# A change to a kernel

A Trainium2 kernel in raw Bass. Each change is traced through the code before it is run; then its result is given, and at the end why.

## The inputs

From the reference program:

~~~python
kernel_name = 'mk_gnn_preln_d2_gnn_r32_d6fd5d'
~~~

The reference program's inputs, by name, type and shape:

~~~text
x: float32 [256, 512]
src: int32 [4352]
dst: int32 [4352]
edge_attr_20: float32 [4352, 20]
edge_attr_4: float32 [4352, 4]
edge_weight: float32 [4352]
L0_gnn_weight: float32 [512, 512]
L0_gnn_bias: float32 [512]
L1_gnn_w_in2f_s: float32 [128, 32]
L1_gnn_w_in2f_v: float32 [128, 32]
L1_gnn_W1: float32 [20, 32]
L1_gnn_b1: float32 [32]
L1_gnn_W2: float32 [32, 192]
L1_gnn_b2: float32 [192]
L1_gnn_w_f2o1_s: float32 [64, 128]
L1_gnn_w_f2o1_v: float32 [64, 128]
L1_gnn_w_f2o2_s: float32 [128, 128]
L1_gnn_w_f2o2_v: float32 [128, 128]
~~~

## The kernel

This version passes the check below.

~~~python
import concourse.bass as bass
from concourse import mybir
from contextlib import ExitStack
def gnn_preln_kernel(nc, x, idx, dst_row, f_t, yr, w0, bias0, w1, w2, b2, w_in, w_o1s, w_o1vt, w_o2s, w_o2v,
                     eye, ident_iota, out):
    fp32 = mybir.dt.float32
    fp32r = mybir.dt.float32r
    bf16 = mybir.dt.bfloat16
    i32 = mybir.dt.int32
    ALU = mybir.AluOpType
    ACT = mybir.ActivationFunctionType
    P = 128
    N, D = x.shape
    NH = N // P
    KD = D // P
    T = dst_row.shape[1] // P
    E = T * P
    TG = 4
    NG = (T + TG - 1) // TG
    F = w1.shape[1] // TG
    B = w_in.shape[0]
    C = 4 * F
    S = 8
    KF = f_t.shape[0]
    RG = 3
    RW = 4
    POOL_FILTERS = (0, 1, 3, 4)
    LATE = NG - 1
    WARM = 8
    PT = T - 7
    LN_EPS = 1e-5
    IS3 = 3.0 ** -0.5
    SB = B ** -0.5
    SF = (2 * F) ** -0.5
    def tiles(g):
        return min(TG, T - TG * g)
    ctx = ExitStack()
    with ctx:
        def sb(name, shape, dt=fp32):
            return ctx.enter_context(nc.sbuf_tensor(name, shape, dt))
        def sem(name):
            return ctx.enter_context(nc.semaphore(name))
        x_sb = sb("x_sb", [P, NH, D])
        idx_sb = sb("idx_sb", [P, 2 * T + N], i32)
        dst_bc = sb("dst_bc", [P, E], i32)
        f_sb = sb("f_sb", [KF, NG * P])
        yr_sb = sb("yr_sb", [P, T, 5])
        w0_sb = sb("w0_sb", [P, KD, D])
        b0_sb = sb("b0_sb", [P, D])
        w1_sb = sb("w1_sb", [KF, P])
        w2_sb = sb("w2_sb", [P, 2 * P])
        w2_hi = sb("w2_hi", [P, 2 * P], fp32r)
        w2_lo = sb("w2_lo", [P, 2 * P], fp32r)
        b2_sb = sb("b2_sb", [96, P])
        win_sb = sb("win_sb", [B, 2 * F])
        o1s_sb = sb("o1s_sb", [2 * F, B])
        o1vt_sb = sb("o1vt_sb", [B, P])
        o2s_sb = sb("o2s_sb", [B, B])
        o2v_sb = sb("o2v_sb", [B, B])
        id_iota = sb("id_iota", [P, P + NH])
        id_sb, iota_c = id_iota[:, 0:P], id_iota[:, P:P + NH]
        eye_sb = sb("eye_sb", [P, NH, N], bf16)
        idf = sb("idf", [P, 2 * T])
        iota_r = sb("iota_r", [P, N], bf16)
        idb = sb("idb", [P, P], bf16)
        dst_b = sb("dst_b", [P, E], bf16)
        Os = sb("Os", [P, T, N], bf16)
        onehot_dst = sb("onehot_dst", [P, T * N], bf16)
        Od = onehot_dst[:, :].rearrange("p (t n) -> p t n", t=T)
        OdT = onehot_dst[:, :].rearrange("p (a e) -> p a e", a=NH)
        OsR = sb("OsR", [P, RG, TG, N], fp32r)
        st6 = sb("st6", [P, NH, 6])
        mv1 = sb("mv1", [P, NH, 2])
        h1 = sb("h1", [P, NH, D])
        h1T = sb("h1T", [P, NH, KD, P])
        xb = sb("xb", [P, NH, D])
        ve = sb("ve", [P, NH])
        neghalf = sb("neghalf", [P, 2 * NH])
        CI = sb("CI", [P, NH, N], bf16)
        A = sb("A", [P, NH, N], fp32r)
        deg = sb("deg", [P, 2 * NH])
        scales = sb("scales", [P, 2 * NH])
        dinv, s1 = scales[:, 0:NH], scales[:, NH:2 * NH]
        hW_hi = sb("hW_hi", [P, NH, D], fp32r)
        hW_lo = sb("hW_lo", [P, NH, D], fp32r)
        x1 = sb("x1", [P, NH, D])
        xsum = sb("xsum", [P, NH])
        sq = sb("sq", [P, NH])
        h2, h2T = h1, h1T
        ve2 = sb("ve2", [P, NH])
        s2 = sb("s2", [P, NH])
        Hr = sb("Hr", [P, NH, C])
        Hp = [sb(f"Hp{i}", [P, NH, C], bf16) for i in range(3)]
        za = sb("za", [P, NG * P])
        hX = sb("hX", [P, NG * P], fp32r)
        hY = sb("hY", [P, NG * P], fp32r)
        ones = sb("ones", [96, P], bf16)
        b2r = sb("b2r", [64, P])
        b2p = sb("b2p", [96, P], bf16)
        y = sb("y", [P, T, 4])
        Wsb = w0_sb
        warmup = sb("warmup", [P, 512], bf16)
        WY = sb("WY", [P, T, S * F])
        late = dst_bc[:].bitcast(fp32)
        M = late[:, 0:RG * TG * S * F].rearrange("p (o b t n) -> p o b t n", o=RG, b=2, t=TG)
        tmp = late[:, RG * TG * S * F:RG * TG * (S + 3) * F].rearrange("p (o t n) -> p o t n", o=RG, t=TG)
        Mh = sb("Mh", [P, RG, 2, TG, 4 * F], fp32r)
        Ml = sb("Ml", [P, RG, 2, TG, 4 * F], fp32r)
        aggT = sb("aggT", [P, 2, N])
        wc_sb = sb("wc_sb", [P, B])
        ta, te, te2, os1T = (za[:, i * N:(i + 1) * N] for i in range(4))
        o_sb = x_sb
        warm = sb("warm", [P, 1])
        bank = [ctx.enter_context(nc.psum_tensor(f"bank{i}", [P, 512], fp32)) for i in range(8)]
        bT = bank[2][:, :].bitcast(bf16)
        (d_x, d_idx, d_dst, d_f, d_yr, d_w0, d_b0, d_w1, d_w2, d_b2, d_win, d_o1s, d_o1v, d_o2s, d_o2v, d_id,
         d_eye, d_out) = [sem("dma_" + n) for n in
                         "x idx dst f yr w0 b0 w1 w2 b2 win o1s o1v o2s o2v id eye out".split()]
        names = ("half warmup idf idb st mv1 ve h1 tp1 h1T hW "
                 "onehot onehot_p adj CI CT A degve scales hW_hi hW_lo L0 xb x1 "
                 "h2 neg_h2 tp2 h2T sq ve2 s2 H Hp0 Hr Hp1 Hp2 "
                 "z zabs zexp zln hT hhi hXlo hYlo w2hi w2lo ones b2r b2p W Wsb "
                 "y WYp WYd dstb OdT OsR "
                 "G part prod MA MB MhA MhB MlA MlB MlA_late MlB_late scat "
                 "scatA aggA aggT wc wcs o1 os1 ta te tl rl os1T fin os2 ov o")
        q = {n: sem("s_" + n) for n in names.split()}
        zb = (bank[2], bank[3], bank[7])
        gbank = (bank[0], bank[1], bank[7])
        fbank = [bank[i] for i in (3, 2, 0, 1, 3, 2, 3, 2, 3)]
        def weighted(g):
            own = [i for i in range(NG) if (i in POOL_FILTERS) == (g in POOL_FILTERS)]
            return q["WYp" if g in POOL_FILTERS else "WYd"], own.index(g) + 1
        def weight_filters(eng, wait_ge, g):
            t0, n = TG * g, tiles(g)
            w = Wsb[:, g % RW, 0:n * P].rearrange("p (t k f) -> p t k f", t=n, k=4)
            wy = WY[:, t0:t0 + n, :].rearrange("p t (k f) -> p t k f", k=S)
            yv = y[:, t0:t0 + n, 1:4].unsqueeze(3).broadcast_to((P, n, 3, F))
            y0 = y[:, t0:t0 + n, 0:1].unsqueeze(3).broadcast_to((P, n, 2, F))
            wait_ge(q["Wsb"], g + 1)
            wait_ge(q["y"], 1)
            eng.tensor_tensor(wy[:, :, 0:8:4, :], w[:, :, 0:2, :], y0, ALU.mult)
            eng.tensor_tensor(wy[:, :, 1:4, :], w[:, :, 2:3, :].broadcast_to((P, n, 3, F)), yv, ALU.mult)
            eng.tensor_tensor(wy[:, :, 5:8, :], w[:, :, 3:4, :].broadcast_to((P, n, 3, F)), yv,
                              ALU.mult).then_inc(weighted(g)[0], 1)
        block = ctx.enter_context(nc.Block())
        @block.sync
        def _(sp):
            sp.dma_start(idx_sb[:], idx).then_inc(d_idx, 16)
            sp.dma_start(w1_sb[:], w1).then_inc(d_w1, 16)
            sp.dma_start(x_sb[:, :, :], x.rearrange("(a p) d -> p a d", p=P)).then_inc(d_x, 16)
            sp.dma_start(w0_sb[:, :, :], w0.rearrange("(k p) n -> p k n", p=P)).then_inc(d_w0, 16)
            sp.dma_start(b0_sb[:], bias0.broadcast_to((P, D))).then_inc(d_b0, 16)
            sp.dma_start(win_sb[:], w_in).then_inc(d_win, 16)
            sp.dma_start(o1s_sb[:], w_o1s).then_inc(d_o1s, 16)
            sp.dma_start(dst_bc[:], dst_row.broadcast_to((P, E))).then_inc(d_dst, 16)
            sp.dma_start(o1vt_sb[:], w_o1vt).then_inc(d_o1v, 16)
            sp.dma_start(o2s_sb[:], w_o2s).then_inc(d_o2s, 16)
            sp.dma_start(o2v_sb[:], w_o2v).then_inc(d_o2v, 16)
            for a in range(NH):
                sp.wait_ge(q["ov"], a + 1)
                sp.dma_start(out[a * P:(a + 1) * P, B:], o_sb[:, a, B:]).then_inc(d_out, 16)
            sp.wait_ge(d_out, 16 * (NH + 1))
        @block.scalar
        def _(act):
            act.dma_start(f_sb[:], f_t).then_inc(d_f, 16)
            act.dma_start(id_iota[:], ident_iota).then_inc(d_id, 16)
            act.dma_start(w2_sb[:], w2).then_inc(d_w2, 16)
            act.dma_start(b2_sb[:], b2).then_inc(d_b2, 16)
            act.dma_start(yr_sb[:, :, :], yr).then_inc(d_yr, 16)
            act.dma_start(eye_sb[:, :, :], eye).then_inc(d_eye, 16)
            nc.scalar.preload_act_table_set("natural_log_exp_and_others")
            def absolute(c):
                lo, hi = 512 * c, min(512 * (c + 1), NG * P)
                act.wait_ge(q["z"], c + 1)
                nc.scalar.activation(za[:, lo:hi], zb[c][:, 0:hi - lo], ACT.Abs).then_inc(q["zabs"], 1)
            absolute(0)
            for a in range(NH):
                act.wait_ge(q["tp1"], a + 1)
                nc.scalar.activation(h1T[:, a, :, :], bank[(6, 1)[a]][:, :], ACT.Copy).then_inc(q["h1T"], 1)
            absolute(1)
            absolute(2)
            act.wait_ge(d_w2, 16)
            nc.scalar.activation(w2_hi[:], w2_sb[:], ACT.Copy).then_inc(q["w2hi"], 1)
            act.wait_ge(q["zabs"], 3)
            nc.scalar.activation(za[:], za[:], ACT.Exp, scale=-1.0).then_inc(q["zexp"], 1)
            act.wait_ge(q["zexp"], 1)
            act.wait_ge(q["half"], 1)
            nc.scalar.activation(za[:], za[:], ACT.Ln, bias=warm[:, 0:1], scale=0.5).then_inc(q["zln"], 1)
            act.wait_ge(q["hT"], 3)
            nc.scalar.activation(hX[0:64, :], za[0:64, :], ACT.Copy).then_inc(q["hhi"], 1)
            nc.scalar.activation(hY[64:128, :], za[64:128, :], ACT.Copy).then_inc(q["hhi"], 1)
            act.wait_ge(d_dst, 16)
            nc.scalar.activation(dst_b[:], dst_bc[:], ACT.Copy).then_inc(q["dstb"], 1)
            def scatter_onehots(g):
                t0, n = TG * g, tiles(g)
                act.wait_ge(q["onehot"], 2 * min(t0 + n, PT))
                if t0 + n > PT:
                    act.wait_ge(q["onehot_p"], 2 * (t0 + n - PT))
                if g >= RG:
                    act.wait_ge(q["scat"], g - RG + 1)
                nc.scalar.activation(OsR[:, g % RG, 0:n, :], Os[:, t0:t0 + n, :], ACT.Copy).then_inc(q["OsR"], 1)
            scatter_onehots(0)
            scatter_onehots(1)
            def filters_out(g):
                act.wait_ge(q["W"], g + 1)
                if g == 0:
                    act.wait_ge(q["hW"], NH)
                if g >= RW:
                    act.wait_ge(*weighted(g - RW))
                n = tiles(g)
                nc.scalar.activation(Wsb[:, g % RW, 0:n * P], fbank[g][:, 0:n * P], ACT.Copy).then_inc(q["Wsb"], 1)
            act.wait_ge(q["scales"], 1)
            for a in range(NH):
                act.wait_ge(q["hW"], a + 1)
                nc.scalar.activation(hW_hi[:, a, :], bank[a][:, :], ACT.Copy, scale=s1[:, a:a + 1]).then_inc(q["hW_hi"], 1)
            filters_out(0)
            act.wait_ge(q["x1"], 1)
            nc.scalar.activation(h2[:, 0, :], x1[:, 0, :], ACT.Identity, bias=xsum[:, 0:1],
                                 scale=-float(D)).then_inc(q["neg_h2"], 1)
            for a in range(NH):
                act.wait_ge(q[("neg_h2", "h2")[a]], 1)
                if a > 0:
                    act.wait_ge(q["sq"], a)
                nc.scalar.activation(za[:, 0:D], h2[:, a, :], ACT.Square, accum_out=sq[:, a:a + 1]).then_inc(q["sq"], 1)
            for g in range(1, 5):
                filters_out(g)
            scatter_onehots(2)
            filters_out(5)
            for g in range(NG):
                n = tiles(g)
                o = g % RG
                act.wait_ge(q["MB"], g + 1)
                if g >= RG:
                    act.wait_ge(q["scat"], g - RG + 1)
                nc.scalar.activation(Mh[:, o, 1, 0:n, :], M[:, o, 1, 0:n, :], ACT.Copy).then_inc(q["MhB"], 1)
                act.wait_ge(q["MA"], g + 1)
                nc.scalar.activation(Mh[:, o, 0, 0:n, :], M[:, o, 0, 0:n, :], ACT.Copy).then_inc(q["MhA"], 1)
                if g == 1:
                    act.wait_ge(q["wc"], 1)
                    nc.scalar.activation(wc_sb[:], bank[6][:, 0:B], ACT.Copy, scale=SF * SB).then_inc(q["wcs"], 1)
                if RG <= g + 1 < NG:
                    scatter_onehots(g + 1)
                if g in (0, 1, 3):
                    filters_out({0: 6, 1: 7, 3: 8}[g])
            act.wait_ge(q["scat"], NG)
            nc.scalar.activation(aggT[:, 1, :], bank[5][:, 0:N], ACT.Copy).then_inc(q["aggT"], 1)
            act.wait_ge(q["os1"], 1)
            nc.scalar.activation(ta[:], bank[2][:, 0:N], ACT.Abs, scale=SF).then_inc(q["ta"], 1)
            act.wait_ge(q["ta"], 1)
            nc.scalar.activation(te[:], ta[:], ACT.Exp, scale=-1.0).then_inc(q["te"], 1)
            act.wait_ge(q["te"], 1)
            nc.scalar.activation(ta[:], te[:], ACT.Ln, bias=warm[:, 0:1], scale=0.5).then_inc(q["tl"], 1)
            act.wait_ge(q["o"], NH)
            act.dma_start(out.rearrange("(a p) d -> p a d", p=P)[:, :, 0:B], o_sb[:, :, 0:B]).then_inc(d_out, 16)
        @block.gpsimd
        def _(pool):
            nc.gpsimd.memset(warm[:], 0.5).then_inc(q["half"], 1)
            nc.gpsimd.memset(neghalf[:], -0.5).then_inc(q["half"], 1)
            nc.gpsimd.memset(ones[:], 1.0).then_inc(q["ones"], 1)
            pool.wait_ge(q["idf"], 2)
            for t in range(PT, T):
                nc.gpsimd.tensor_scalar(Os[:, t, :], iota_r[:], idf[:, t:t + 1], None, ALU.is_equal).then_inc(q["onehot_p"], 1)
                nc.gpsimd.tensor_scalar(Od[:, t, :], iota_r[:], idf[:, T + t:T + t + 1], None,
                                        ALU.is_equal).then_inc(q["onehot_p"], 1)
            pool.wait_ge(d_b2, 16)
            nc.gpsimd.tensor_copy(b2p[:], b2_sb[:]).then_inc(q["b2p"], 1)
            pool.wait_ge(q["b2p"], 1)
            nc.gpsimd.tensor_tensor(b2r[:], b2_sb[0:64, :], b2p[0:64, :], ALU.subtract).then_inc(q["b2r"], 1)
            pool.wait_ge(q["b2r"], 1)
            nc.gpsimd.tensor_copy(b2p[0:64, :], b2r[:]).then_inc(q["b2p"], 1)
            pool.wait_ge(q["b2p"], 2)
            nc.gpsimd.tensor_tensor(b2p[0:32, :], b2r[0:32, :], b2p[0:32, :], ALU.subtract).then_inc(q["b2p"], 1)
            pool.wait_ge(q["b2p"], 3)
            pool.wait_ge(q["hhi"], 2)
            nc.gpsimd.tensor_tensor(hY[0:64, :], za[64:128, :], hY[64:128, :].bitcast(fp32),
                                    ALU.subtract).then_inc(q["hYlo"], 1)
            pool.wait_ge(q["hYlo"], 1)
            pool.wait_ge(q["degve"], 1)
            pool.wait_ge(q["half"], 2)
            nc.gpsimd.tensor_tensor(scales[:], deg[:], neghalf[:], ALU.pow).then_inc(q["scales"], 1)
            pool.wait_ge(d_b0, 16)
            pool.wait_ge(d_x, 16)
            nc.gpsimd.tensor_tensor(xb[:, :, :], x_sb[:, :, :], b0_sb[:].unsqueeze(1).broadcast_to((P, NH, D)),
                                    ALU.add).then_inc(q["xb"], 1)
            pool.wait_ge(d_yr, 16)
            nc.gpsimd.tensor_tensor(y[:, :, :], yr_sb[:, :, 0:4], yr_sb[:, :, 4:5].broadcast_to((P, T, 4)),
                                    ALU.mult).then_inc(q["y"], 1)
            weight_filters(nc.gpsimd, pool.wait_ge, 0)
            pool.wait_ge(q["sq"], NH)
            nc.gpsimd.tensor_scalar(ve2[:], sq[:], B / D, LN_EPS * D * D * B, ALU.mult, ALU.add).then_inc(q["ve2"], 1)
            pool.wait_ge(q["ve2"], 1)
            nc.gpsimd.tensor_tensor(s2[:], ve2[:], neghalf[:, 0:NH], ALU.pow).then_inc(q["s2"], 1)
            weight_filters(nc.gpsimd, pool.wait_ge, 1)
            weight_filters(nc.gpsimd, pool.wait_ge, 3)
            weight_filters(nc.gpsimd, pool.wait_ge, 4)
            for g in range(LATE):
                n = tiles(g)
                o = g % RG
                pool.wait_ge(q["MhB"], g + 1)
                if g >= RG:
                    pool.wait_ge(q["scat"], g - RG + 1)
                nc.gpsimd.tensor_tensor(Ml[:, o, 1, 0:n, :], M[:, o, 1, 0:n, :], Mh[:, o, 1, 0:n, :].bitcast(fp32),
                                        ALU.subtract).then_inc(q["MlB"], 1)
                if g < LATE - 1:
                    pool.wait_ge(q["MhA"], g + 1)
                    nc.gpsimd.tensor_tensor(Ml[:, o, 0, 0:n, :], M[:, o, 0, 0:n, :], Mh[:, o, 0, 0:n, :].bitcast(fp32),
                                            ALU.subtract).then_inc(q["MlA"], 1)
        @block.vector
        def _(dve):
            def onehots(t0, t1):
                for t in range(t0, t1):
                    nc.vector.tensor_scalar(Os[:, t, :], iota_r[:], idf[:, t:t + 1], None, ALU.is_equal).then_inc(q["onehot"], 1)
                    nc.vector.tensor_scalar(Od[:, t, :], iota_r[:], idf[:, T + t:T + t + 1], None,
                                            ALU.is_equal).then_inc(q["onehot"], 1)
            nc.vector.memset(warmup[:], 0.0).then_inc(q["warmup"], 1)
            dve.wait_ge(d_idx, 16)
            nc.vector.tensor_copy(iota_r[:], idx_sb[:, 2 * T:]).then_inc(q["idf"], 1)
            nc.vector.tensor_copy(idf[:], idx_sb[:, 0:2 * T]).then_inc(q["idf"], 1)
            dve.wait_ge(q["idf"], 2)
            onehots(0, 6)
            dve.wait_ge(d_x, 16)
            for a in range(NH):
                nc.vector.bn_stats(st6[:, a, :], x_sb[:, a, :]).then_inc(q["st"], 1)
                dve.wait_ge(q["st"], a + 1)
                nc.vector.bn_aggr(mv1[:, a, :], st6[:, a, :]).then_inc(q["mv1"], 1)
                dve.wait_ge(q["mv1"], a + 1)
                nc.vector.tensor_scalar(h1[:, a, :], x_sb[:, a, :], mv1[:, a, 0:1], 0.0, ALU.subtract,
                                        ALU.max).then_inc(q["h1"], 1)
            nc.vector.tensor_scalar(ve[:], mv1[:, :, 1], LN_EPS, None, ALU.add).then_inc(q["ve"], 1)
            onehots(6, 16)
            dve.wait_ge(d_id, 16)
            nc.vector.tensor_copy(idb[:], id_sb).then_inc(q["idb"], 1)
            dve.wait_ge(q["w2hi"], 1)
            nc.vector.tensor_tensor(w2_lo[:], w2_sb[:], w2_hi[:].bitcast(fp32), ALU.subtract).then_inc(q["w2lo"], 1)
            dve.wait_ge(d_o1s, 16)
            nc.vector.tensor_scalar(o1s_sb[F:2 * F, :], o1s_sb[F:2 * F, :], IS3, None, ALU.mult).then_inc(q["o1"], 1)
            dve.wait_ge(q["zln"], 1)
            for c in range(3):
                lo, hi = 512 * c, min(512 * (c + 1), NG * P)
                nc.vector.scalar_tensor_tensor(za[:, lo:hi], zb[c][:, 0:hi - lo], 0.0, za[:, lo:hi],
                                               ALU.max, ALU.add).then_inc(q["hT"], 1)
            onehots(16, PT)
            dve.wait_ge(q["adj"], 1)
            dve.wait_ge(d_eye, 16)
            for a in range(NH):
                nc.vector.scalar_tensor_tensor(CI[:, a, :], bank[4 + a][:, 0:N], 1.0, eye_sb[:, a, :], ALU.min,
                                               ALU.add).then_inc(q["CI"], 1)
            dve.wait_ge(q["CT"], 1)
            for a in range(NH):
                dve.wait_ge(q["CI"], a + 1)
                nc.vector.scalar_tensor_tensor(A[:, a, :], bT[:, a * N:(a + 1) * N], 0.0, CI[:, a, :], ALU.add,
                                               ALU.max, accum_out=deg[:, a:a + 1]).then_inc(q["A"], 1)
            dve.wait_ge(q["A"], NH)
            dve.wait_ge(q["ve"], 1)
            nc.vector.tensor_tensor(deg[:, NH:2 * NH], deg[:, 0:NH], ve[:], ALU.mult).then_inc(q["degve"], 1)
            def node_onehots(a, c):
                lo, hi = c * E // 2, (c + 1) * E // 2
                nc.vector.tensor_scalar(OdT[:, a, lo:hi], dst_b[:, lo:hi], iota_c[:, a:a + 1], None,
                                        ALU.is_equal).then_inc(q["OdT"], 1)
            dve.wait_ge(q["hhi"], 1)
            nc.vector.tensor_tensor(hX[64:128, :], za[0:64, :], hX[0:64, :].bitcast(fp32), ALU.subtract).then_inc(q["hXlo"], 1)
            dve.wait_ge(q["dstb"], 1)
            node_onehots(0, 0)
            for a in range(NH):
                dve.wait_ge(q["hW_hi"], a + 1)
                nc.vector.scalar_tensor_tensor(hW_lo[:, a, :], bank[a][:, :], s1[:, a:a + 1],
                                               hW_hi[:, a, :].bitcast(fp32), ALU.mult, ALU.subtract).then_inc(q["hW_lo"], 1)
            node_onehots(1, 0)
            dve.wait_ge(q["xb"], 1)
            for a in range(NH):
                dve.wait_ge(q["L0"], a + 1)
                nc.vector.scalar_tensor_tensor(x1[:, a, :], bank[4 + a][:, :], dinv[:, a:a + 1], xb[:, a, :], ALU.mult,
                                               ALU.add, accum_out=xsum[:, a:a + 1]).then_inc(q["x1"], 1)
            dve.wait_ge(q["x1"], 2)
            nc.vector.tensor_scalar(h2[:, 1, :], x1[:, 1, :], float(D), xsum[:, 1:2], ALU.mult,
                                    ALU.subtract).then_inc(q["h2"], 1)
            for a in range(NH):
                dve.wait_ge(q["tp2"], a + 1)
                nc.vector.tensor_scalar(h2T[:, a, :, :], bank[6 + a][:, :].rearrange("p (k n) -> p k n", k=KD),
                                        (-1.0, 1.0)[a], 0.0, ALU.mult, ALU.max).then_inc(q["h2T"], 1)
            node_onehots(0, 1)
            dve.wait_ge(q["s2"], 1)
            def high(a):
                dve.wait_ge(q["H"], a + 1)
                nc.vector.tensor_scalar(Hp[0][:, a, :], bank[6 + a][:, 0:C], s2[:, a:a + 1], None,
                                        ALU.mult).then_inc(q["Hp0"], 1)
            def rest(a):
                dve.wait_ge(q["Hp0"], a + 1)
                nc.vector.scalar_tensor_tensor(Hr[:, a, :], bank[6 + a][:, 0:C], s2[:, a:a + 1], Hp[0][:, a, :], ALU.mult,
                                               ALU.subtract).then_inc(q["Hr"], 1)
            def middle(a):
                dve.wait_ge(q["Hr"], a + 1)
                nc.vector.tensor_copy(Hp[1][:, a, :], Hr[:, a, :]).then_inc(q["Hp1"], 1)
            def low(a):
                dve.wait_ge(q["Hp1"], a + 1)
                nc.vector.tensor_tensor(Hp[2][:, a, :], Hr[:, a, :], Hp[1][:, a, :], ALU.subtract).then_inc(q["Hp2"], 1)
            high(0)
            rest(0)
            high(1)
            middle(0)
            rest(1)
            low(0)
            middle(1)
            low(1)
            weight_filters(nc.vector, dve.wait_ge, 2)
            for g in range(NG):
                t0, n, o = TG * g, tiles(g), g % RG
                G = gbank[o][:, 0:n * C].rearrange("p (t c f) -> p t c f", t=n, c=4)
                wy = WY[:, t0:t0 + n, :].rearrange("p t (k f) -> p t k f", k=S)
                mA, mB = (M[:, o, b, 0:n, :].rearrange("p t (k f) -> p t k f", k=4) for b in range(2))
                tc = tmp[:, o, 0:n, :].rearrange("p t (c f) -> p t c f", c=3)
                dve.wait_ge(q["G"], g + 1)
                dve.wait_ge(*weighted(g))
                if g >= RG:
                    dve.wait_ge(q["MlA"], g - RG + 1)
                sn = G[:, :, 0:1, :]
                nc.vector.tensor_tensor(mB[:, :, 0:4:2, :], sn.broadcast_to((P, n, 2, F)), wy[:, :, 2:4, :], ALU.mult)
                nc.vector.tensor_tensor(mB[:, :, 1:4:2, :], G[:, :, 2:4, :], wy[:, :, 4:5, :].broadcast_to((P, n, 2, F)),
                                        ALU.mult).then_inc(q["MB"], 1)
                nc.vector.tensor_tensor(tc, G[:, :, 1:4, :], wy[:, :, 5:8, :], ALU.mult).then_inc(q["part"], 1)
                nc.vector.tensor_tensor(mA[:, :, 0:4:2, :], sn.broadcast_to((P, n, 2, F)), wy[:, :, 0:2, :], ALU.mult)
                nc.vector.tensor_tensor(mA[:, :, 3, :], G[:, :, 1, :], wy[:, :, 4, :], ALU.mult).then_inc(q["prod"], 1)
                dve.wait_ge(q["part"], g + 1)
                nc.vector.tensor_reduce(mA[:, :, 1, :], tc.rearrange("p t c f -> p t f c"), mybir.AxisListType.X,
                                        ALU.add).then_inc(q["MA"], 1)
                if g == 0:
                    node_onehots(1, 1)
                elif g <= 4:
                    weight_filters(nc.vector, dve.wait_ge, g + 4)
            for g, b, rounded, left in ((LATE - 1, 0, "MhA", "MlA_late"), (LATE, 0, "MhA", "MlA_late"),
                                        (LATE, 1, "MhB", "MlB_late")):
                o, n = g % RG, tiles(g)
                dve.wait_ge(q[rounded], g + 1)
                nc.vector.tensor_tensor(Ml[:, o, b, 0:n, :], M[:, o, b, 0:n, :], Mh[:, o, b, 0:n, :].bitcast(fp32),
                                        ALU.subtract).then_inc(q[left], 1)
            dve.wait_ge(q["scatA"], 1)
            nc.vector.tensor_copy(aggT[:, 0, :], bank[4][:, 0:N]).then_inc(q["aggA"], 1)
            dve.wait_ge(q["ta"], 1)
            nc.vector.tensor_scalar(te2[:], bank[2][:, 0:N], SF, 0.0, ALU.mult, ALU.max).then_inc(q["rl"], 1)
            for a in range(NH):
                dve.wait_ge(q["fin"], a + 1)
                ov = o_sb[:, a, B:].rearrange("p (d c) -> p c d", c=3)
                xv = x1[:, a, B:].rearrange("p (d c) -> p c d", c=3)
                xz = bank[a][:, 0:2 * B].rearrange("p (c d) -> p c d", c=2)
                nc.vector.tensor_tensor(ov[:, 0:3:2, :], xz, xv[:, 0:3:2, :], ALU.add)
                nc.vector.tensor_tensor(ov[:, 1, :], bank[6 + a][:, 0:B], xv[:, 1, :], ALU.add).then_inc(q["ov"], 1)
                if a == 0:
                    dve.wait_ge(q["tl"], 1)
                    dve.wait_ge(q["rl"], 1)
                    nc.vector.tensor_tensor(os1T[:], te2[:], ta[:], ALU.add).then_inc(q["os1T"], 1)
            for a in range(NH):
                dve.wait_ge(q["os2"], a + 1)
                nc.vector.scalar_tensor_tensor(o_sb[:, a, 0:B], bank[2 + a][:, 0:B], SB, x1[:, a, 0:B], ALU.mult,
                                               ALU.add).then_inc(q["o"], 1)
        @block.tensor
        def _(pe):
            pe.wait_ge(q["warmup"], 1)
            for _ in range(WARM):
                nc.tensor.matmul(bank[0][:, :], warmup[:, 0:P], warmup[:], start=True, stop=True)
            def adjacency(ts):
                for t in ts:
                    if t < PT:
                        pe.wait_ge(q["onehot"], 2 * t + 2)
                    else:
                        pe.wait_ge(q["onehot_p"], 2 * (t - PT) + 2)
                    for a in range(NH):
                        last = nc.tensor.matmul(bank[4 + a][:, 0:N], Os[:, t, a * P:(a + 1) * P], Od[:, t, :],
                                                start=(t == 0), stop=(t == PT - 1))
                if t == PT - 1:
                    last.then_inc(q["adj"], 1)
            adjacency(range(0, 3))
            pe.wait_ge(d_f, 16)
            pe.wait_ge(d_w1, 16)
            def hidden(c):
                lo, hi = 512 * c, min(512 * (c + 1), NG * P)
                nc.tensor.matmul(zb[c][:, 0:hi - lo], w1_sb[:], f_sb[:, lo:hi], start=True, stop=True).then_inc(q["z"], 1)
            hidden(0)
            hidden(1)
            pe.wait_ge(d_id, 16)
            for a in range(NH):
                pe.wait_ge(q["h1"], a + 1)
                for k in range(KD):
                    last = nc.tensor.transpose(bank[(6, 1)[a]][:, k * P:(k + 1) * P], h1[:, a, k * P:(k + 1) * P], id_sb)
                last.then_inc(q["tp1"], 1)
                if a == 0:
                    adjacency(range(3, 5))
            hidden(2)
            pe.wait_ge(d_w0, 16)
            def first_layer(a, k0, k1):
                pe.wait_ge(q["h1T"], a + 1)
                for k in range(k0, k1):
                    last = nc.tensor.matmul(bank[a][:, :], h1T[:, a, k, :], w0_sb[:, k, :], start=(k == 0), stop=(k == KD - 1))
                if k1 == KD:
                    last.then_inc(q["hW"], 1)
            def filters(g):
                n = tiles(g)
                if g == 0:
                    pe.wait_ge(q["hXlo"], 1)
                    pe.wait_ge(q["hYlo"], 1)
                    pe.wait_ge(q["w2lo"], 1)
                    pe.wait_ge(q["b2p"], 3)
                    pe.wait_ge(q["ones"], 1)
                if g == 1:
                    pe.wait_ge(q["A"], NH)
                before = [i for i in range(g) if fbank[i] is fbank[g]]
                if before:
                    pe.wait_ge(q["Wsb"], before[-1] + 1)
                ps = fbank[g][:, 0:n * P]
                nc.tensor.matmul(ps, ones[:], b2p[:].unsqueeze(1).broadcast_to((96, n, P)), start=True, stop=False)
                for i, stack in enumerate((hX, hY)[0:n // 2]):
                    for part in (w2_hi, w2_lo):
                        last = nc.tensor.matmul(ps[:, 2 * P * i:2 * P * (i + 1)], stack[:, g * P:(g + 1) * P], part[:],
                                                start=False, stop=(2 * i + 2 == n and part is w2_lo))
                last.then_inc(q["W"], 1)
            first_layer(0, 0, KD)
            adjacency([5, *range(PT, T - 3), *range(6, 16), T - 3, T - 2, *range(16, 22), T - 1,
                       *range(22, PT)])
            first_layer(1, 0, 1)
            pe.wait_ge(q["idb"], 1)
            pe.wait_ge(q["CI"], NH)
            for a in range(NH):
                for b in range(NH):
                    last = nc.tensor.transpose(bT[:, a * N + b * P:a * N + (b + 1) * P], CI[:, b, a * P:(a + 1) * P], idb[:])
            last.then_inc(q["CT"], 1)
            first_layer(1, 1, KD)
            filters(0)
            for p, (part, ready) in enumerate(((hW_hi, "hW_hi"), (hW_lo, "hW_lo"))):
                for b in range(NH):
                    pe.wait_ge(q[ready], b + 1)
                    for a in range(NH):
                        last = nc.tensor.matmul(bank[4 + a][:, :], A[:, b, a * P:(a + 1) * P], part[:, b, :],
                                                start=(b == 0 and p == 0), stop=(b == NH - 1 and p == 1))
                        if b == NH - 1 and p == 1:
                            last.then_inc(q["L0"], 1)
            filters(1)
            filters(2)
            def transposes(a):
                pe.wait_ge(q[("neg_h2", "h2")[a]], 1)
                for k in range(4):
                    src = h2[:, a, 0:B] if k == 0 else h2[:, a, B:].rearrange("p (b c) -> p c b", c=3)[:, k - 1, :]
                    last = nc.tensor.transpose(bank[6 + a][:, k * P:(k + 1) * P], src, id_sb)
                last.then_inc(q["tp2"], 1)
            def node_channels(a):
                pe.wait_ge(q["h2T"], a + 1)
                for k in range(4):
                    w = win_sb[:, 0:F] if k == 0 else win_sb[:, F:2 * F]
                    last = nc.tensor.matmul(bank[6 + a][:, k * F:(k + 1) * F], h2T[:, a, k, :], w, start=True, stop=True)
                last.then_inc(q["H"], 1)
            transposes(0)
            transposes(1)
            filters(3)
            pe.wait_ge(d_win, 16)
            node_channels(0)
            node_channels(1)
            filters(4)
            filters(5)
            def gather(g):
                if g == 0:
                    pe.wait_ge(q["OdT"], NH)
                    pe.wait_ge(q["Hp2"], NH)
                if (TG * g + tiles(g)) * P > E // 2:
                    pe.wait_ge(q["OdT"], 2 * NH)
                if gbank[g % RG] in fbank:
                    pe.wait_ge(q["Wsb"], max(i for i in range(NG) if fbank[i] is gbank[g % RG]) + 1)
                if g >= RG:
                    pe.wait_ge(q["prod"], g - RG + 1)
                for j in range(tiles(g)):
                    t = TG * g + j
                    for a in range(NH):
                        for i in range(3):
                            last = nc.tensor.matmul(gbank[g % RG][:, j * C:(j + 1) * C], OdT[:, a, t * P:(t + 1) * P],
                                                    Hp[i][:, a, :], start=(a == 0 and i == 0), stop=(a == NH - 1 and i == 2))
                last.then_inc(q["G"], 1)
            def scatter(g):
                pe.wait_ge(q["OsR"], g + 1)
                for b in (1, 0) if g < LATE else (0, 1):
                    if g == LATE:
                        pe.wait_ge(q[("MlA_late", "MlB_late")[b]], 2 - b)
                    elif (g, b) == (LATE - 1, 0):
                        pe.wait_ge(q["MlA_late"], 1)
                    else:
                        pe.wait_ge(q[("MlA", "MlB")[b]], g + 1)
                    for j in range(tiles(g)):
                        t = TG * g + j
                        for part in (Mh, Ml):
                            last = nc.tensor.matmul(bank[4 + b][:, 0:N], part[:, g % RG, b, j, :], OsR[:, g % RG, j, :],
                                                    start=(t == 0 and part is Mh), stop=(t == T - 1 and part is Ml))
                    if g == LATE and b == 0:
                        last.then_inc(q["scatA"], 1)
                last.then_inc(q["scat"], 1)
            LAG = 2
            for g in range(NG + LAG):
                if g < NG:
                    gather(g)
                    if g in (0, 1, 3):
                        filters({0: 6, 1: 7, 3: 8}[g])
                if g == LAG:
                    pe.wait_ge(d_o1v, 16)
                    pe.wait_ge(d_o2v, 16)
                    nc.tensor.matmul(bank[6][:, 0:B], o1vt_sb[:], o2v_sb[:], start=True, stop=True).then_inc(q["wc"], 1)
                if g >= LAG:
                    scatter(g - LAG)
            pe.wait_ge(q["aggA"], 1)
            pe.wait_ge(q["o1"], 1)
            nc.tensor.matmul(bank[2][:, 0:N], o1s_sb[:], aggT[0:64, 0, :], start=True, stop=True).then_inc(q["os1"], 1)
            pe.wait_ge(q["aggT"], 1)
            pe.wait_ge(q["wcs"], 1)
            pe.wait_ge(d_o2s, 16)
            for a in range(NH):
                n = slice(a * P, (a + 1) * P)
                nc.tensor.matmul(bank[a][:, 0:B], aggT[64:128, 0, n], wc_sb[64:128, :], start=True, stop=True)
                nc.tensor.matmul(bank[a][:, B:2 * B], aggT[64:128, 1, n], wc_sb[64:128, :], start=True, stop=True)
                nc.tensor.matmul(bank[6 + a][:, 0:B], aggT[0:64, 1, n], wc_sb[0:64, :], start=True,
                                 stop=True).then_inc(q["fin"], 1)
            pe.wait_ge(q["os1T"], 1)
            for a in range(NH):
                n = slice(a * P, (a + 1) * P)
                nc.tensor.matmul(bank[2 + a][:, 0:B], os1T[:, n], o2s_sb[:], start=True, stop=True).then_inc(q["os2"], 1)
def kernel(x, src, dst, edge_attr_20, edge_attr_4, edge_weight, L0_gnn_weight, L0_gnn_bias, L1_gnn_w_in2f_s,
           L1_gnn_w_in2f_v, L1_gnn_W1, L1_gnn_b1, L1_gnn_W2, L1_gnn_b2, L1_gnn_w_f2o1_s, L1_gnn_w_f2o1_v,
           L1_gnn_w_f2o2_s, L1_gnn_w_f2o2_v):
    import ml_dtypes
    import numpy as np
    import concourse.bacc as bacc
    from concourse.bass_utils import run_bass_kernel_spmd
    g = {k: np.asarray(v) for k, v in locals().items() if isinstance(v, object) and hasattr(v, "shape")}
    P, TG = 128, 4
    E, R = g["edge_attr_20"].shape
    F = g["L1_gnn_W1"].shape[1]
    T = E // P
    NG = -(-T // TG)
    N = g["x"].shape[0]
    def edges_on_partitions(a):
        return np.ascontiguousarray(np.moveaxis(a.reshape(T, P, *a.shape[1:]), 0, 1))
    f = np.zeros((TG, R + 1, NG, P), np.float32)
    tiled = g["edge_attr_20"].reshape(T, P, R)
    for t in range(T):
        f[t % TG, :R, t // TG] = tiled[t].T
    f[:, R] = 1.0
    w1 = np.zeros((TG, R + 1, TG, F), np.float32)
    w2 = np.zeros((2, 2, F, 2, 4, F), np.float32)
    order = [0, 3, 2, 1]
    w2k = g["L1_gnn_W2"].reshape(F, F, 6).transpose(0, 2, 1)[:, order]
    b2k = g["L1_gnn_b2"].reshape(F, 6).T[order].reshape(-1)
    for j in range(TG):
        w1[j, :R, j] = g["L1_gnn_W1"]
        w1[j, R, j] = g["L1_gnn_b1"]
        w2[:, j % 2, :, j % 2] = w2k
    b2 = np.zeros((96, 4 * F), np.float32)
    b2[0::32] = b2k
    bf = ml_dtypes.bfloat16
    eye = np.zeros((P, N // P, N), bf)
    for a in range(N // P):
        eye[:, a, a * P:(a + 1) * P] = np.eye(P, dtype=bf)
    o1v_t = np.ascontiguousarray(g["L1_gnn_w_f2o1_v"].T)
    arrays = {
        "x": g["x"],
        "idx": np.concatenate([edges_on_partitions(g["src"]), edges_on_partitions(g["dst"]),
                               np.broadcast_to(np.arange(N, dtype=g["src"].dtype), (P, N))], 1),
        "dst_row": g["dst"].reshape(1, E),
        "f_t": f.reshape(TG * (R + 1), NG * P),
        "yr": np.concatenate([edges_on_partitions(g["edge_attr_4"]), edges_on_partitions(g["edge_weight"])[..., None]], 2),
        "w0": g["L0_gnn_weight"],
        "bias0": g["L0_gnn_bias"].reshape(1, -1),
        "w1": w1.reshape(TG * (R + 1), TG * F),
        "w2": w2.reshape(4 * F, 8 * F),
        "b2": b2,
        "w_in": np.concatenate([g["L1_gnn_w_in2f_s"], g["L1_gnn_w_in2f_v"]], 1),
        "w_o1s": g["L1_gnn_w_f2o1_s"],
        "w_o1vt": np.concatenate([o1v_t, o1v_t], 1),
        "w_o2s": g["L1_gnn_w_f2o2_s"],
        "w_o2v": g["L1_gnn_w_f2o2_v"],
        "eye": eye,
        "ident_iota": np.concatenate([np.eye(P, dtype=np.float32), np.arange(N, dtype=np.float32).reshape(N // P, P).T], 1),
    }
    arrays = {k: np.ascontiguousarray(v) for k, v in arrays.items()}
    nc = bacc.Bacc("TRN2", target_bir_lowering=False, num_devices=1)
    args = [nc.dram_tensor(k, v.shape, mybir.dt.from_np(v.dtype), kind="ExternalInput").ap() for k, v in arrays.items()]
    out = nc.dram_tensor("out", g["x"].shape, mybir.dt.float32, kind="ExternalOutput").ap()
    gnn_preln_kernel(nc, *args, out)
    r = run_bass_kernel_spmd(nc, [arrays], core_ids=[0])
    return r.results[0]["out"]
~~~

## The check

Each version is built for the chip and then run in the instruction-level simulator with its race detector on. The run must end, and the outputs must be finite and agree with the reference within bounds. A version can fail by a data race, a semaphore race, a deadlock, NaN or inf, wrong values, a read of memory that it has not written, or a refusal by the build. The simulator fills memory that was never written with NaN and refuses most reads of bytes that still belong to an earlier tile.

## Change 1, to the kernel above

~~~diff
--- before.py
+++ after.py
@@ -24,6 +24,7 @@
     KF = f_t.shape[0]
     RG = 3
     RW = 4
+    RY = 6
     POOL_FILTERS = (0, 1, 3, 4)
     LATE = NG - 1
     WARM = 8
@@ -63,11 +64,9 @@
         idf = sb("idf", [P, 2 * T])
         iota_r = sb("iota_r", [P, N], bf16)
         idb = sb("idb", [P, P], bf16)
-        dst_b = sb("dst_b", [P, E], bf16)
         Os = sb("Os", [P, T, N], bf16)
-        onehot_dst = sb("onehot_dst", [P, T * N], bf16)
-        Od = onehot_dst[:, :].rearrange("p (t n) -> p t n", t=T)
-        OdT = onehot_dst[:, :].rearrange("p (a e) -> p a e", a=NH)
+        OdT = sb("OdT", [P, NH, E])
+        Od = OdT[:, 0, :].bitcast(bf16).rearrange("p (t n) -> p t n", t=T)
         OsR = sb("OsR", [P, RG, TG, N], fp32r)
         st6 = sb("st6", [P, NH, 6])
         mv1 = sb("mv1", [P, NH, 2])
@@ -89,8 +88,7 @@
         h2, h2T = h1, h1T
         ve2 = sb("ve2", [P, NH])
         s2 = sb("s2", [P, NH])
-        Hr = sb("Hr", [P, NH, C])
-        Hp = [sb(f"Hp{i}", [P, NH, C], bf16) for i in range(3)]
+        H = sb("H", [P, NH, C])
         za = sb("za", [P, NG * P])
         hX = sb("hX", [P, NG * P], fp32r)
         hY = sb("hY", [P, NG * P], fp32r)
@@ -100,7 +98,7 @@
         y = sb("y", [P, T, 4])
         Wsb = w0_sb
         warmup = sb("warmup", [P, 512], bf16)
-        WY = sb("WY", [P, T, S * F])
+        WY = sb("WY", [P, RY, TG, S * F])
         late = dst_bc[:].bitcast(fp32)
         M = late[:, 0:RG * TG * S * F].rearrange("p (o b t n) -> p o b t n", o=RG, b=2, t=TG)
         tmp = late[:, RG * TG * S * F:RG * TG * (S + 3) * F].rearrange("p (o t n) -> p o t n", o=RG, t=TG)
@@ -118,9 +116,9 @@
                          "x idx dst f yr w0 b0 w1 w2 b2 win o1s o1v o2s o2v id eye out".split()]
         names = ("half warmup idf idb st mv1 ve h1 tp1 h1T hW "
                  "onehot onehot_p adj CI CT A degve scales hW_hi hW_lo L0 xb x1 "
-                 "h2 neg_h2 tp2 h2T sq ve2 s2 H Hp0 Hr Hp1 Hp2 "
+                 "h2 neg_h2 tp2 h2T sq ve2 s2 H Hs "
                  "z zabs zexp zln hT hhi hXlo hYlo w2hi w2lo ones b2r b2p W Wsb "
-                 "y WYp WYd dstb OdT OsR "
+                 "y WYp WYd OdT OsR "
                  "G part prod MA MB MhA MhB MlA MlB MlA_late MlB_late scat "
                  "scatA aggA aggT wc wcs o1 os1 ta te tl rl os1T fin os2 ov o")
         q = {n: sem("s_" + n) for n in names.split()}
@@ -133,7 +131,7 @@
         def weight_filters(eng, wait_ge, g):
             t0, n = TG * g, tiles(g)
             w = Wsb[:, g % RW, 0:n * P].rearrange("p (t k f) -> p t k f", t=n, k=4)
-            wy = WY[:, t0:t0 + n, :].rearrange("p t (k f) -> p t k f", k=S)
+            wy = WY[:, g % RY, 0:n, :].rearrange("p t (k f) -> p t k f", k=S)
             yv = y[:, t0:t0 + n, 1:4].unsqueeze(3).broadcast_to((P, n, 3, F))
             y0 = y[:, t0:t0 + n, 0:1].unsqueeze(3).broadcast_to((P, n, 2, F))
             wait_ge(q["Wsb"], g + 1)
@@ -189,8 +187,6 @@
             act.wait_ge(q["hT"], 3)
             nc.scalar.activation(hX[0:64, :], za[0:64, :], ACT.Copy).then_inc(q["hhi"], 1)
             nc.scalar.activation(hY[64:128, :], za[64:128, :], ACT.Copy).then_inc(q["hhi"], 1)
-            act.wait_ge(d_dst, 16)
-            nc.scalar.activation(dst_b[:], dst_bc[:], ACT.Copy).then_inc(q["dstb"], 1)
             def scatter_onehots(g):
                 t0, n = TG * g, tiles(g)
                 act.wait_ge(q["onehot"], 2 * min(t0 + n, PT))
@@ -222,8 +218,13 @@
                 if a > 0:
                     act.wait_ge(q["sq"], a)
                 nc.scalar.activation(za[:, 0:D], h2[:, a, :], ACT.Square, accum_out=sq[:, a:a + 1]).then_inc(q["sq"], 1)
-            for g in range(1, 5):
+            for g in range(1, 4):
                 filters_out(g)
+            act.wait_ge(q["s2"], 1)
+            for a in range(NH):
+                act.wait_ge(q["H"], a + 1)
+                nc.scalar.activation(H[:, a, :], bank[6 + a][:, 0:C], ACT.Copy, scale=s2[:, a:a + 1]).then_inc(q["Hs"], 1)
+            filters_out(4)
             scatter_onehots(2)
             filters_out(5)
             for g in range(NG):
@@ -355,11 +356,11 @@
             nc.vector.tensor_tensor(deg[:, NH:2 * NH], deg[:, 0:NH], ve[:], ALU.mult).then_inc(q["degve"], 1)
             def node_onehots(a, c):
                 lo, hi = c * E // 2, (c + 1) * E // 2
-                nc.vector.tensor_scalar(OdT[:, a, lo:hi], dst_b[:, lo:hi], iota_c[:, a:a + 1], None,
+                nc.vector.tensor_scalar(OdT[:, a, lo:hi], dst_bc[:, lo:hi], iota_c[:, a:a + 1], None,
                                         ALU.is_equal).then_inc(q["OdT"], 1)
             dve.wait_ge(q["hhi"], 1)
             nc.vector.tensor_tensor(hX[64:128, :], za[0:64, :], hX[0:64, :].bitcast(fp32), ALU.subtract).then_inc(q["hXlo"], 1)
-            dve.wait_ge(q["dstb"], 1)
+            dve.wait_ge(d_dst, 16)
             node_onehots(0, 0)
             for a in range(NH):
                 dve.wait_ge(q["hW_hi"], a + 1)
@@ -379,36 +380,16 @@
                 nc.vector.tensor_scalar(h2T[:, a, :, :], bank[6 + a][:, :].rearrange("p (k n) -> p k n", k=KD),
                                         (-1.0, 1.0)[a], 0.0, ALU.mult, ALU.max).then_inc(q["h2T"], 1)
             node_onehots(0, 1)
-            dve.wait_ge(q["s2"], 1)
-            def high(a):
-                dve.wait_ge(q["H"], a + 1)
-                nc.vector.tensor_scalar(Hp[0][:, a, :], bank[6 + a][:, 0:C], s2[:, a:a + 1], None,
-                                        ALU.mult).then_inc(q["Hp0"], 1)
-            def rest(a):
-                dve.wait_ge(q["Hp0"], a + 1)
-                nc.vector.scalar_tensor_tensor(Hr[:, a, :], bank[6 + a][:, 0:C], s2[:, a:a + 1], Hp[0][:, a, :], ALU.mult,
-                                               ALU.subtract).then_inc(q["Hr"], 1)
-            def middle(a):
-                dve.wait_ge(q["Hr"], a + 1)
-                nc.vector.tensor_copy(Hp[1][:, a, :], Hr[:, a, :]).then_inc(q["Hp1"], 1)
-            def low(a):
-                dve.wait_ge(q["Hp1"], a + 1)
-                nc.vector.tensor_tensor(Hp[2][:, a, :], Hr[:, a, :], Hp[1][:, a, :], ALU.subtract).then_inc(q["Hp2"], 1)
-            high(0)
-            rest(0)
-            high(1)
-            middle(0)
-            rest(1)
-            low(0)
-            middle(1)
-            low(1)
+            node_onehots(1, 1)
             weight_filters(nc.vector, dve.wait_ge, 2)
             for g in range(NG):
-                t0, n, o = TG * g, tiles(g), g % RG
+                n, o = tiles(g), g % RG
                 G = gbank[o][:, 0:n * C].rearrange("p (t c f) -> p t c f", t=n, c=4)
-                wy = WY[:, t0:t0 + n, :].rearrange("p t (k f) -> p t k f", k=S)
+                wy = WY[:, g % RY, 0:n, :].rearrange("p t (k f) -> p t k f", k=S)
                 mA, mB = (M[:, o, b, 0:n, :].rearrange("p t (k f) -> p t k f", k=4) for b in range(2))
                 tc = tmp[:, o, 0:n, :].rearrange("p t (c f) -> p t c f", c=3)
+                if g == 0:
+                    dve.wait_ge(q["OdT"], 2 * NH)
                 dve.wait_ge(q["G"], g + 1)
                 dve.wait_ge(*weighted(g))
                 if g >= RG:
@@ -423,9 +404,7 @@
                 dve.wait_ge(q["part"], g + 1)
                 nc.vector.tensor_reduce(mA[:, :, 1, :], tc.rearrange("p t c f -> p t f c"), mybir.AxisListType.X,
                                         ALU.add).then_inc(q["MA"], 1)
-                if g == 0:
-                    node_onehots(1, 1)
-                elif g <= 4:
+                if 1 <= g <= 4:
                     weight_filters(nc.vector, dve.wait_ge, g + 4)
             for g, b, rounded, left in ((LATE - 1, 0, "MhA", "MlA_late"), (LATE, 0, "MhA", "MlA_late"),
                                         (LATE, 1, "MhB", "MlB_late")):
@@ -557,7 +536,7 @@
             def gather(g):
                 if g == 0:
                     pe.wait_ge(q["OdT"], NH)
-                    pe.wait_ge(q["Hp2"], NH)
+                    pe.wait_ge(q["Hs"], NH)
                 if (TG * g + tiles(g)) * P > E // 2:
                     pe.wait_ge(q["OdT"], 2 * NH)
                 if gbank[g % RG] in fbank:
@@ -567,9 +546,8 @@
                 for j in range(tiles(g)):
                     t = TG * g + j
                     for a in range(NH):
-                        for i in range(3):
-                            last = nc.tensor.matmul(gbank[g % RG][:, j * C:(j + 1) * C], OdT[:, a, t * P:(t + 1) * P],
-                                                    Hp[i][:, a, :], start=(a == 0 and i == 0), stop=(a == NH - 1 and i == 2))
+                        last = nc.tensor.matmul(gbank[g % RG][:, j * C:(j + 1) * C], OdT[:, a, t * P:(t + 1) * P], H[:, a, :],
+                                                start=(a == 0), stop=(a == NH - 1))
                 last.then_inc(q["G"], 1)
             def scatter(g):
                 pe.wait_ge(q["OsR"], g + 1)
~~~

### Trace

1. Hunks in order.
 - `RY = 6` is added.
 - `dst_b` is removed. `onehot_dst` is replaced by `OdT` fp32 [P, NH, E], with `Od` as a bf16 view of row 0.
 - `Hr` and `Hp` give way to `H` fp32.
 - `WY` becomes a ring [P, 6, 4, S*F].
 - Semaphores `Hp0 Hr Hp1 Hp2 dstb` go and `Hs` comes.
 - `weight_filters` indexes `g % RY`.
 - The ACT cast to `dst_b` and its wait on `d_dst` go.
 - ACT gains the H scaling between `filters_out(3)` and `filters_out(4)`.
 - `node_onehots` reads int32 `dst_bc` after DVE waits for `d_dst`.
 - The DVE splitting is removed and `node_onehots(1, 1)` moves before the loop.
 - The loop reads the WY ring and waits `OdT` 4 at g=0.
 - `gather` waits `Hs` and issues two fp32 matmuls per tile instead of six.

2. Shapes. P=128, N=256, D=512, NH=2, C=128 and F=32. `fbank` has nine entries, so NG=9. The even tile count required by `filters` makes T 34 or 36. With T=34, E=4352. Row 0 of `OdT` is 4352*4 = 17408 bytes, or 8704 bf16, and T*N = 8704, so the view fits exactly. The equality E*2 = T*128*2 = T*N also holds for T=36. The bitcast is on a slice whose innermost step is 1, so halving the element width stays well formed. Its partition step must scale to the whole row of both halves; the printed lines do not show the builder's arithmetic, but the byte layout is unambiguous.

3. Space, T=34. Removed: 8704 + 17408 + 1024 + 1536 + 34816 = 63488 bytes. Added: 34816 + 1024 + 24576 = 60416. The total shrinks by 3072, and for T=36 it shrinks too.

4. Does writing `OdT[:, 0]` destroy `Od` while PE still reads it? `node_onehots(0, 0)` comes after `dve.wait_ge(q["adj"], 1)`. `adj` is raised on the matmul of t = PT-1, and the adjacency list ends with `*range(22, PT)`, so it is the last adjacency matmul issued. The skill page on TensorE has matmuls finish in program order, so all reads of `Od` are over. The Pool's writes to `Od` were waited for by PE through `onehot_p` before that. Row 1 of `OdT` aliases nothing.

5. `dst_bc` also backs `M` and `tmp`: 3072 + 1152 = 4224 words of at least 4352. Who reads it as int32 now? Only the four DVE `node_onehots`. Do they see landed data? DVE waits `d_dst` at 16 before the first one. Do M writes overtake the reads? `OdT` counts (0,0), (1,0), (0,1), (1,1) = 4, and the first M write at g=0 stands behind `dve.wait_ge(q["OdT"], 2 * NH)`. All four are issued earlier on the same queue, so the wait is met. ACT and Pool first touch M after `MB` or a semaphore derived from it, which puts them after the DMA by transitivity.

6. Operand legality. `tensor_scalar` takes int32 SBUF input, an fp32 [P,1] scalar and fp32 output. VectorE converts integers to fp32, exact below 2^24; node ids are below 256. The compare gives 0.0 or 1.0. In `gather`, `OdT` and `H` are both plain fp32, as `w1_sb` and `f_sb` are in `hidden`. The output of 128 columns lies within one bank; four tiles fill 512 columns. Each tile's pair is start at a=0 and stop at a=1, on its own columns, consecutively. A later start clears bits of finished columns only, so no sum is lost.

7. H on ACT: `scale=s2[:, a:a + 1]` with Copy has the same form as `s1`. `s2` is written by Pool and awaited by `act.wait_ge(q["s2"], 1)`. `H` a+1 is raised by the last of the four node matmuls. PE then writes bank 7 for a=1 while ACT may read bank 6: different banks. Bank 7 is next written by gather(2) and bank 6 by the `wc` matmul, both after gather(0), which waited `Hs` at 2. Could DVE still be reading bank 7? Its `h2T` read of bank 7 ended before `node_channels(1)`, which waits `h2T` at 2. The removed `Hp2` wait has its replacement.

8. Could the new ACT waits close a cycle? `s2` needs Pool to pass `weight_filters(0)` (`Wsb` 1, raised by `filters_out(0)` earlier on ACT; `y` needs only DMA) and `sq` 2, also earlier on ACT. `H` 2 needs PE past `filters(3)`, whose bank 1 has no earlier filter and so no `Wsb` wait, and past `h2T` 2 on DVE, which precedes everything moved. `filters_out(1..3)` need `W` 2..4, all issued by PE before `node_channels`. ACT then reaches `filters_out(4)`: `W` 5 needs `Wsb` 1, and `weighted(0)` is `WYp` 1. `filters_out(5)` needs `W` 6 (PE needs `Wsb` 2) and `WYp` 2, which Pool reaches after s2. No cycle there.

9. DVE now does `node_onehots(1, 1)`, then `weight_filters(2)` with `Wsb` 3, supplied by ACT before its H waits. gather(0) needs `OdT` 2, `Hs` 2 and `Wsb` 3; gather(1) needs `Wsb` 4. The loop's `G` 1 wait follows. gather(4) covers (16+4)*128 = 2560 > 2176 and waits `OdT` 4, already satisfied without the loop. The two first increments are the first halves of both a, so gather(0..3), ending at tile 16 <= 17, reads written data.

10. WY ring. Are live slots overwritten? Groups 0..5 use slots 0..5 afresh. `weight_filters(6)` runs at the end of DVE loop g=2 and takes slot 0, last read in g=0. 7 runs at g=3 on slot 1, read in g=1. 8 runs at g=4 on slot 2, read in g=2. All these readers are earlier DVE instructions, and waiting for `part` g+1 shows a DVE instruction issued later than those reads complete on a strict FIFO engine. Against Pool's writes of slots 0 and 1, DVE waited `WYp` 1 and 2 in loops 0 and 1. Pool only writes 0, 1, 3, 4, so it never reuses a slot.

11. Are reads of the ring fresh? `weighted(6)` is `WYd` 3 in order 2, 5, 6, 7, 8; g=6 waits 3, g=7 waits 4 and g=8 waits 5. `Wsb` recycling waits keep their numbering: `filters_out(6)` waits `WYd` 1, `filters_out(7)` `WYp` 3, `filters_out(8)` `WYp` 4. A leftover use of `t0` in the DVE loop would be an undefined name; the printed body uses only `n` and `o`. No printed line still names `dst_b`, `Hp`, `Hr` or `dstb`.

12. Weighing: no fault was found. The riskiest new access is the M write over int32 `dst_bc`, closed by `dve.wait_ge(q["OdT"], 2 * NH)`; next is the WY slot reuse, closed by DVE order with the `part` wait. The remaining doubt is the builder's handling of the widened bitcast on a slice and the int32 compare. The forecast is a pass.

Verdict before the run: it passes the check (chance of passing: 90 in 100).

### Result

The version passed the check. It also gave the right result on a Trainium2 chip.

## Why change 1 passed

A near version failed with a data race:

~~~text
RaceCondition: Single-core race (core 0)
WRITE(dst_bc) without proper synchronization with prior op READ(dst_bc) which is DVE instruction #87, but this WRITE is only synchronized with DVE instructions through #85.
Prior Instruction I-434 : DVE TensorScalarPtr out=[dt.float32@OdT_set+6528:[[8704, 128], [1, 2176]]] in=[dt.int32@dst_bc_set+2176:[[4352, 128], [1, 2176]], dt.float32@id_iota_set+129:[[130, 128], [1, 1]]] op0=AluOpType.is_equal reverse0=False op1=AluOpType.bypass reverse1=False apply_transpose=False is_tensor_scalar_addr=False is_scalar_tensor_tensor=False is_tensor_tensor_scan=False negate_second_output=False  update:S[s_OdT]++1
[cut]
~~~

From that version to this one:

~~~diff
--- before.py
+++ after.py
@@ -389,4 +389,6 @@
                 mA, mB = (M[:, o, b, 0:n, :].rearrange("p t (k f) -> p t k f", k=4) for b in range(2))
                 tc = tmp[:, o, 0:n, :].rearrange("p t (c f) -> p t c f", c=3)
+                if g == 0:
+                    dve.wait_ge(q["OdT"], 2 * NH)
                 dve.wait_ge(q["G"], g + 1)
                 dve.wait_ge(*weighted(g))
~~~

The fragile place is `dst_bc`. The loop's `M` and `tmp` are float views of its bytes, and after the change `node_onehots` reads `dst_bc` itself. In the kernel before the change DVE read the copy `dst_b`. Only ACT read `dst_bc`, and `dve.wait_ge(q["dstb"], 1)` put that read before any loop write.

The near version lacks only `dve.wait_ge(q["OdT"], 2 * NH)` at g == 0. Its message names the unprotected read: input offset 2176, output offset 6528 = 4352 + 2176, which is `node_onehots(1, 1)`. The message does not print the writer. It is likely the g = 0 product into `tc`: `tmp` starts at word 3072, inside the read range 2176 to 4351, while the g = 0 part of `M` covers only words 0 to 1023.

DVE's `G` wait cannot cover this read, because `gather(0)` waited only for `OdT` at 2, and the fourth increment belongs to (1, 1). The message says the write was synchronized only through #85, while the read is #87. Waiting for 4 covers all four reads.

The deciding rule comes from the message: a later write on the same engine needs proper synchronization with the earlier read, here a wait that covers it. The skill page on VectorE measures missing waits for read-after-write only, so harm from this write-after-read on a chip is not run.

The trace in hindsight. The forecast was right. Step 5 decided it: four `OdT` increments, then the g = 0 wait before any write to the aliased bytes. It spoke of "the first M write" and did not work out that the g = 0 overlap with the last read lies in `tmp`; that is a gap. The offsets in the message give E = 4352, hence T = 34, as steps 2 and 3 assumed. The pass settles the doubts of steps 2 and 12 about the bitcast view `Od` and the int32 compare. In step 2 the builder's partition arithmetic for the bitcast rested on code that is not printed.

To carry over. When a change drops a private copy and reads a buffer whose bytes are reused through another view, find the last such read and check that a wait covering that read (or, on the same engine, a wait or an explicit drain) stands before the first overlapping write, even on the same engine.
